# Transformer layers with gated feed-forward, mixture of experts and causal attention

A Trainium2 kernel in raw Bass, and a series of changes to it. Each change is traced through the code, then its result is given.

On the host, `Order` models the engine clocks from `TAKES` and lays out one list, `order.steps`; `tensor`, `vector`, `scalar`, `gpsimd` and `sync` each walk that list and emit their own share of every step. Steps pass data through SBUF buffers and the eight PSUM banks of `PSA`, and semaphores order them: a step waits for its sources, and `emptied` waits until the last reader of a bank or buffer has finished. `Once` leaves out a wait whose count the same engine has already waited for. Where the model sees an idle stretch on the tensor engine, `fill` inserts a `keep` step, whose matmuls on `IDB` write an unused bank that nobody reads. From `mark` on, the tensor engine runs one of two bodies, chosen by `FI`: with or without the `WL` terms.

## The inputs

The reference program's inputs, by name, type and shape:

~~~text
L0_attn_x: float32 [16, 256, 128]
L0_attn_W_theta: float32 [32, 128]
L0_attn_W_phi: float32 [32, 128]
L0_attn_W_g: float32 [128, 128]
L0_ffn_w1_w: float32 [512, 128]
L0_ffn_w1_s: float32 [512]
L0_ffn_w2_w: float32 [512, 128]
L0_ffn_w2_s: float32 [512]
L0_ffn_h1_w: float32 [512, 512]
L0_ffn_h1_s: float32 [512]
L0_ffn_h2_w: float32 [512, 512]
L0_ffn_h2_s: float32 [512]
L0_ffn_w3_w: float32 [128, 512]
L0_ffn_w3_s: float32 [128]
L1_attn_W_Q: float32 [128, 128]
L1_attn_W_K: float32 [128, 128]
L1_attn_W_V: float32 [128, 128]
L1_attn_W_O: float32 [128, 128]
L1_ffn_Wr: float32 [8, 128]
L1_ffn_A: float32 [8, 64, 128]
L1_ffn_Bw: float32 [8, 128, 64]
~~~

## The kernel

This version passes the check below. Parts that the changes do not touch are left out, as marked.

~~~python
from contextlib import ExitStack
from dataclasses import dataclass, field
import numpy as np
import concourse.bass as bass
from concourse import mybir
F32 = mybir.dt.float32
F32R = mybir.dt.float32r
BF16 = mybir.dt.bfloat16
ALU = mybir.AluOpType
ACT = mybir.ActivationFunctionType
AX = mybir.AxisListType.X
NB = 16
S = 256
D = 128
HID = 512
NC = 8
TC = 512
NH = 16
DHEAD = 8
EPS = 1e-5
NEG = -1.0e30
SCALE = float(1.0 / np.sqrt(np.float32(DHEAD)))
PARTS = [(0, 1024), (1024, 3072), (3072, 5632)]
@dataclass
class Step:
    name: str
    n: int
    c: int = 0
    j: int = 0
    h: int = 0
    u: int = 0
    g: int = 0
    s: int = 0
    kind: str = ""
    b: int = 0
    b2: int = 0
    i: int = 0
    x: int = 0
    emptied: list = field(default_factory=list)
    emptied2: list = field(default_factory=list)
# ... lines 41 to 44 left out
TAKES = {
    "weights": [("V", 2.0, 2.1)], "scan": [("A", 1.9, 2.0)], "second_parts": [("V", 0.6, 0.6)],
    "flag": [("P", 0.1, 0.2), ("V", 0.1, 0.15)], "mark": [("P", 0.1, 0.1)],
    "stat": [("V", 1.39, 1.48)], "power": [("G", 1.02, 1.03)], "scaled": [("V", 0.07, 0.15)],
    "norm": [("V", 0.51, 0.6), ("G", 1.54, 1.57)], "norm_a": [("A", 1.54, 1.65)],
    "xtf": [("P", 0.36, 0.6), ("A", 0.48, 0.59), ("V", 0.6, 0.69)], "xta": [("P", 0.36, 0.6), ("A", 0.48, 0.59)],
    "xtp": [("P", 0.36, 0.6), ("A", 0.48, 0.59)],
    "up": [("P", 0.92, 1.07)], "silu": [("A", 0.57, 0.68)], "mul": [("V", 0.66, 0.75)],
    "split": [("A", 0.49, 0.6), ("V", 0.6, 0.69)], "hid": [("P", 0.92, 1.07)], "gelu": [("A", 0.69, 0.66)],
    "down": [("P", 0.92, 1.07)], "y": [("A", 0.57, 0.67)], "back": [("P", 0.37, 0.6), ("V", 0.6, 0.68)],
    "theta": [("P", 0.98, 1.05), ("A", 0.48, 0.57)], "phi": [("P", 0.44, 0.71), ("A", 0.32, 0.43)],
# ... lines 56 to 59 left out
    "qk": [("P", 0.95, 1.02), ("V", 1.9, 2.05)], "turned": [("G", 1.23, 1.27)],
    "cast0": [("A", 0.52, 0.62), ("S", 0.95, 0.95), ("D", 2.5)], "rest0": [("G", 1.11, 1.16)],
    "cast1": [("A", 0.52, 0.62), ("S", 0.95, 0.95), ("D", 2.5)],
    "rest1": [("G", 1.12, 1.16), ("S", 0.95, 0.95), ("D", 2.3)], "reloc": [("S", 2.95, 2.95), ("D", 3.6)],
    "value": [("P", 0.83, 1.05), ("A", 0.48, 0.59)], "vexp": [("A", 0.31, 0.41)], "ones": [("G", 2.64, 2.7)],
    "pass1": [("P", 0.35, 0.51), ("V", 0.868, 0.95)], "peak": [("V", 0.88, 1.0)],
    "max_out": [("P", 0.22, 0.29), ("V", 0.2, 0.27), ("S", 1.18, 1.18), ("D", 3.2)],
    "pass2": [("P", 0.18, 0.34), ("A", 0.69, 0.81), ("G", 0.59, 0.63)],
    "weigh": [("P", 0.79, 0.86), ("A", 0.27, 0.38)], "ot_out": [("S", 0.45, 0.45), ("D", 6.6)],
    "vl_in": [("S", 1.12, 1.12), ("D", 3.7)], "recip": [("V", 1.66, 1.74)], "norm_out": [("G", 0.68, 0.72)],
    "proj": [("P", 0.64, 0.71), ("V", 0.33, 0.41)], "store": [("S", 0.9, 0.9)], "sel": [("S", 0.5, 0.5)],
    "spread": [("P", 3.6, 3.8), ("V", 2.15, 2.3)],
}
HOPS = {"P": 0.06, "V": 0.04, "A": 0.04, "G": 0.08, "S": 0.05}
BESIDE = ("norm",)
KINDS = {"up": "r", "hid": "r", "down": "r", "pass1": "h", "pass2": "h"}
TABLES = {"silu": "silu", "gelu": "gelu", "pass2": "exp"}
AHEAD = 0.0
KEPT = 4
QUEUED = 1.5
LEAD = 14
FILLED = 0.65
QUEUE = [(0, 0), (0, 1), (0, 2)] + [(p, c - 3 * p) for c in range(3, NC) for p in (0, 1)] + [(1, 5), (1, 6), (1, 7)]
class Ring:
    def __init__(self, ids):
        self.ids, self.i = list(ids), -1
        self.free = {k: [] for k in self.ids}
    def get(self, order):
        while True:
            for k in range(len(self.ids)):
                i = self.ids[(self.i + 1 + k) % len(self.ids)]
                free = self.free[i]
                if free is not None and order.left(free) <= order.clock["P"] + AHEAD:
                    self.i = self.ids.index(i)
                    self.free[i] = None
                    return i, free
            yield
class Order:
    def __init__(self):
        self.steps, self.count = [], {}
        self.clock = dict.fromkeys("PVAGS", 0.0)
        self.lnr = Ring(range(3))
        self.xtr = Ring(range(2))
        self.sr = Ring((6, 7))
        self.gr = Ring(range(3))
        self.l0r = Ring(range(1))
        self.moer = Ring(range(2))
        self.xpr = Ring(range(2))
        self.rope = Ring(range(1))
        self.yr = Ring(range(1))
        self.bank = [[] for _ in range(6)]
        self.jobs = []
        self.l0_done = set()
        self.queue = list(QUEUE)
        self.ups = 0
        self.last_down = {}
        self.dead = []
        self.first = None
        self.turn = {"prep": 0, "reloc": 0, "peaks": 0, "probs": 0}
        self.qfree = [None] * KEPT
        self.vfree = [None] * KEPT
        self.otfree = [[], []]
        self.vcfree = [[], []]
        self.hmfree = []
        self.pbfree = [[], [], [], []]
        self.outs = [0] * NC
        self.table = self.pe = ""
        self.idle_from = 0.0
        self.lay()
    def put(self, name, **k):
        n = self.count.get(name, 0)
        self.count[name] = n + 1
        st = Step(name, n, **k)
        self.steps.append(st)
        src = list(st.src) if isinstance(st.src, (list, tuple)) else [st.src]
        if name in ("hid", "down"):
            src = src[st.x:st.x + 2]
        ready = max([s.at["A"] if s.name in ("cast0", "cast1") else s.done for s in src if s is not None]
                    + [self.left(st.emptied)])
        later = self.left(st.emptied2)
        t = ready
        for i, (eng, us, *way) in enumerate(TAKES[name]):
            if eng == "D":
                t += us
                continue
            if eng == "P":
                kind = KINDS.get(name, "f")
                self.clock["P"] += 0.08 * (kind != "h" and self.pe == "h")
                self.pe = kind
            if eng == "A":
                table = "gelu" if name == "tanh" and self.table == "silu" else TABLES.get(name, self.table)
                self.clock["A"] += 1.29 * (table != self.table)
                self.table = table
            if i or name == "up":
                t = max(t, later - 0.45 * (name == "up"))
            s0 = max((ready if name in BESIDE else t) + HOPS[eng], self.clock[eng])
            if eng == "P":
                self.fill(s0)
                self.idle_from = s0 + us
            self.note(eng, s0, s0 + us, name)
            self.clock[eng] = s0 + us
            t = st.at[eng] = s0 + way[0]
        st.done = max([t] + [st.at[e] for e in st.at if name in BESIDE])
        return st
    def fill(self, t):
        free = {b: f for b, f in [*enumerate(self.bank), *self.sr.free.items()] if f}
        if not free or not self.count.get("mark"):
            return
        b = min(free, key=lambda b: self.left(free[b]))
        n = int((t - max(self.idle_from, self.left(free[b]) + 0.06) - 0.15) * FILLED / 0.06)
        if n > 1:
            self.note("P", max(self.idle_from, self.left(free[b]) + 0.06), max(self.idle_from, self.left(free[b]) + 0.06) + 0.06 * n, "keep")
            k = self.count.get("keep", 0)
            self.count["keep"] = k + 1
            self.steps.insert(-1, Step("keep", k, x=n, b=b, emptied=free[b]))
    def note(self, eng, a, z, name):
        pass
    def left(self, steps):
        return max([s.at["A"] if s.name == "pass2" else s.at["V"] - 0.25 if s.name == "logit" else s.done
                    for s in steps or []] + [0.0])
    def add(self, prio, job):
        self.jobs.append((prio, len(self.steps), job))
    def run(self):
        while self.jobs:
            n = len(self.steps)
            self.jobs.sort(key=lambda j: (j[0]() if callable(j[0]) else j[0], j[1]))
            for j in list(self.jobs):
                if next(j[2], "end") == "end":
                    self.jobs.remove(j)
                if len(self.steps) > n:
                    break
            else:
                self.clock["P"] += 0.1
                assert self.clock["P"] < 1e4, "no job can go on"
    def until(self, t):
        while self.clock["P"] + AHEAD < t:
            yield
    def single(self):
        while True:
            ok = [b for b in range(6) if self.bank[b] is not None and self.left(self.bank[b]) <= self.clock["P"] + AHEAD]
            if ok:
                b = min(ok, key=lambda b: self.left(self.bank[b]))
                free, self.bank[b] = self.bank[b], None
                return b, free
            yield
    def pair(self, eng):
        while True:
            for b in (4, 2, 0):
                if self.clock[eng] < self.clock["P"] + QUEUED and self.bank[b] is not None and self.bank[b + 1] is not None and self.left(self.bank[b] + self.bank[b + 1]) <= self.clock["P"] + AHEAD:
                    return b
            yield
    def layer_norm(self, kind, c, src):
        i, free = yield from self.lnr.get(self)
        st = self.put("stat", kind=kind, c=c, i=i, emptied=free, src=src)
        yield from self.until(st.done - 0.5)
        st = self.put("power", kind=kind, c=c, i=i, src=st)
        yield from self.until(st.done - 0.3)
        if kind == "n":
            st = self.put("scaled", c=c, i=i, src=st)
        nm = self.put("norm_a" if kind == "n" else "norm", kind=kind, c=c, i=i, src=st)
        yield from self.until(nm.done)
        return i, nm
    def feed(self, s, box):
        p, c = box["ffn"]
        while p and c not in self.l0_done:
            yield
        i, nm = yield from self.layer_norm("f", c, None)
        b, free = yield from self.sr.get(self)
        xt = self.put("xtf", c=c, s=s, i=i, b=b, emptied=free, src=nm)
        self.lnr.free[i] = [xt]
        self.sr.free[b] = [xt]
        box["xt"] = xt
    def next_feed(self, s):
        if not self.queue:
            return None
        box = {"ffn": self.queue.pop(0)}
        self.add(1, self.feed(s, box))
        return box
    def stream(self, s):
        box = self.next_feed(s)
        while box:
            p, c = box["ffn"]
            first = (p, c) == QUEUE[0]
            while "xt" not in box:
                yield
            xt = box["xt"]
            yield from self.until(xt.done)
            parts, last = [], None
            for j in range(4):
# ... lines 249 to 254 left out
                self.bank[b], self.bank[b2] = [si], [h]
                if last is not None:
                    parts.append(self.put("split", c=c, j=j - 1, s=s, g=0, i=last.i, src=last))
                    self.gr.free[last.i] = [parts[-1]]
# ... lines 259 to 302 left out
    def ending(self, p, c, b, mm):
        _, free = yield from self.yr.get(self)
        y = self.put("y", c=c, b=b, src=mm, emptied=free)
        self.bank[b] = [y]
        yield from self.until(y.done)
        b, free = yield from self.sr.get(self)
        bk = self.put("back", c=c, b=b, emptied=free, src=y)
        self.sr.free[b] = [bk]
        self.yr.free[0] = [bk]
        self.add(2, self.first_moe(c, bk) if p else self.attn0(c, bk))
    def normed_T(self, kind, c, src):
        yield from self.until(src.done - 0.5)
        i, nm = yield from self.layer_norm(kind, c, src)
        x, xfree = yield from self.xtr.get(self)
        b, free = yield from self.sr.get(self)
        xt = self.put("xta", c=c, i=i, x=x, b=b, emptied=free, emptied2=xfree, src=nm)
        self.lnr.free[i] = [xt]
        self.sr.free[b] = [xt]
        yield from self.until(xt.done)
        return x, xt
# ... lines 323 to 366 left out
    def first_moe(self, c, src):
        o = yield from self.moe(c, src, "m")
        yield from self.prepare(c, o)
# ... lines 370 to 403 left out
    def opening(self):
        for n in range(KEPT):
            m = 1 if n < 3 else 2
            while len(self.dead) < m:
                yield
            yield from self.until(self.dead[m - 1].done)
            self.qfree[n] = self.vfree[n] = [self.put("ones", i=n, x=m, src=self.dead[m - 1])]
        self.put("sel")
# ... lines 412 to 424 left out
    def lead(self):
        return 5.5 if self.count.get("pass1", 0) < self.count.get("pass2", 0) + LEAD else 6.5
    def peaks(self, u, rl):
        while self.turn["peaks"] != u:
            yield
        yield from self.until(rl.done)
        for i in range(8):
            k = yield from self.pair("V")
            p1 = self.put("pass1", u=u, g=i, src=rl, b=k, emptied=self.bank[k] + self.bank[k + 1])
            self.bank[k] = self.bank[k + 1] = [p1]
            yield
        self.turn["peaks"] += 1
        self.add(3.5, self.maxima(u, p1))
    def maxima(self, u, p1):
        yield from self.until(p1.done - 0.3)
        pk = self.put("peak", u=u, src=p1, emptied=self.hmfree)
        yield from self.until(pk.done)
        b, free = yield from self.sr.get(self)
        mx = self.put("max_out", u=u, b=b, emptied=free, src=pk)
        self.hmfree = [mx]
        self.sr.free[b] = [mx]
        yield from self.until(mx.done)
        self.add(6, self.probs(u, mx))
# ... lines 448 to 472 left out
    def weigh(self, u, g):
        b, free = yield from self.sr.get(self)
        w = self.put("weigh", u=u, g=g, b=b, emptied=free, emptied2=self.otfree[u % 2])
        self.sr.free[b] = [w]
        self.pbfree[2 * g % 4] = self.pbfree[2 * g % 4 + 1] = [w]
        self.last_weigh = w
# ... lines 479 to 506 left out
    def lay(self):
        self.put("weights", j=0)
        self.add(3, self.stream(0))
        self.add(3, self.stream(1))
        self.add(4, self.opening())
        self.run()
class Once:
    def __init__(self, e, seen=None):
        self.e, self.seen = e, dict(seen or {})
    def wait_ge(self, sem, n):
        if n > 0 and self.seen.get(id(sem), 0) < n:
            self.e.wait_ge(sem, n)
            self.seen[id(sem)] = n
def build(nc, I, out):
    order = Order()
    with ExitStack() as ctx:
        def sb(name, shape, dt=F32):
            return ctx.enter_context(nc.sbuf_tensor(name, shape, dt))
        def sem(name):
            return ctx.enter_context(nc.semaphore(name))
        X = sb("X", [128, 32, D])
        IDN = sb("IDN", [128, 128])
        IDB = sb("IDB", [128, 128], BF16)
        IM = sb("IM", [128, 2, 128], BF16)
        MK = sb("MK", [128, 2, 2, 128], BF16)
        SC = sb("SC", [128, 17])
        TH = sb("TH", [128, 32])
        PG = sb("PG", [128, 160])
        WR = sb("WR", [128, 8])
        WQ = sb("WQ", [128, 3, 128])
        WO = sb("WO", [128, 128])
        COS = sb("COS", [128, S])
        SIN = sb("SIN", [128, S])
        MHALF = sb("MHALF", [128, 4])
        ST = sb("ST", [128, 3, 4, 6])
        MV = sb("MV", [128, 3, 4, 2])
        VE = sb("VE", [128, 3, 4])
        RS = sb("RS", [128, 3, 4])
        NR = sb("NR", [128, 3, 4])
        XN = sb("XN", [128, 3, 4, 128])
        XT = sb("XT", [128, 2, TC])
        TOP = sb("TOP", [128, 2, 2, 8])
        WHO = sb("WHO", [128, 2, 2, 8], mybir.dt.uint32)
        BOTH = sb("BOTH", [1, 2, 2, 2], mybir.dt.uint32)
        DF = sb("DF", [128, 2, 2])
        TT = sb("TT", [128, 2, 2])
        GS = sb("GS", [128, 2, 2, 2])
        PT = sb("PT", [128, 8, 128])
        WT = sb("WT", [128, 2, 128])
        WB = sb("WB", [128, 2, 2, 128])
        FL = sb("FL", [128, 3])
        FS = sb("FS", [128, 4])
        FI = sb("FI", [1, 1], mybir.dt.int32)
        Y = sb("Y", [128, TC])
        THT = sb("THT", [32, TC])
        PH = sb("PH", [128, 4, 160])
        MM = sb("MM", [32, 2, 128])
        XP = sb("XP", [128, 2, TC])
        AE = XT[:, 0, :].rearrange("p (k d) -> p k d", k=4)
        BT = XT[:, 1, :].rearrange("p (k d) -> p k d", k=4)
        MASKS = XP[:, 0, :].rearrange("p (k d) -> p k d", k=4)
        RA = sb("RA", [128, 2, TC])
        MX = sb("MX", [128, 2, 3, NH])
        HM = sb("HM", [128, 2, 2, NH], BF16)
        MT = sb("MT", [32, 2, S], BF16)
        def staged(stack, name, shape, dt=F32):
            return stack.enter_context(nc.sbuf_tensor(name, shape, dt))
# ... lines 574 to 576 left out
        VS = sb("VS", [128, 32, 128])
        CB = sb("CB", [128, 2, 3, TC], BF16)
        first = ExitStack()
        XH, XL, PH_, PL_ = {}, {}, {}, {}
# ... lines 581 to 586 left out
        G = staged(first, "G", [128, 3, TC])
        WH = staged(first, "WH", [128, 5632], F32R)
        WL = staged(first, "WL", [128, 5632], F32R)
        first.close()
        QS, KS, VA = {}, {}, {}
# ... lines 592 to 595 left out
        PB = sb("PB", [128, 4, 3, 2, 128])
        OT = [sb(f"OT{n}", [128, 4, S]) for n in range(2)]
        VC = sb("VC", [128, 2, S])
        LC = sb("LC", [128, 2, S])
        SEL = sb("SEL", [128, 8, 128])
        PSA = ctx.enter_context(nc.psum_tensor("PSA", [128, 8, 512], F32))
        DQ = nc.dram_tensor("dq", [NB, 6, 2, 8, 8, S], BF16)
        DKK = nc.dram_tensor("dk", [NB, 6, 2, 8, 8, S], BF16)
        DO = nc.dram_tensor("do", [NB, 4, 32, 4, S], F32)
# ... lines 605 to 634 left out
        def bank(i):
            return PSA[:, i, :]
        def chunk(c):
            return X[:, 4 * c:4 * c + 4, :].rearrange("p a d -> p (a d)")
        def cut(t, k):
            return t[:, TC * k:TC * k + TC]
# ... lines 641 to 646 left out
        for st in order.steps:
            ages[id(st)] = x_age.get(st.c, 0)
            if st.name in ("back", "att0", "expert", "proj"):
                k += 1
                x_age[st.c] = nth_x[id(st)] = k
        def emptied(w, steps):
            for st in steps:
                m = st.n + 1
                if st.name == "xtf":
                    w.wait_ge(v_xl, m)
                elif st.name == "xta":
                    w.wait_ge(a_xt, m)
                elif st.name == "xtp":
                    w.wait_ge(a_xp, m)
                elif st.name == "silu":
                    w.wait_ge(a_silu, m)
                elif st.name == "mul":
                    w.wait_ge(v_h, m)
                elif st.name == "split":
                    w.wait_ge(v_lo, m)
                elif st.name == "y":
                    w.wait_ge(a_y, m)
                elif st.name in ("back", "att0", "expert", "proj"):
                    w.wait_ge(v_x, nth_x[id(st)])
                elif st.name == "flag":
                    w.wait_ge(v_flag, m)
                elif st.name == "theta":
                    w.wait_ge(a_theta, m)
                elif st.name == "phi":
                    w.wait_ge(a_phi, m)
                elif st.name == "pg":
                    w.wait_ge(a_pg, m)
                elif st.name == "logit":
                    w.wait_ge(v_who, 2 * m)
                elif st.name == "table":
                    w.wait_ge(v_table, m)
                elif st.name == "qk":
                    w.wait_ge(v_turn, 3 * m - 1)
                elif st.name == "value":
                    w.wait_ge(a_value, m)
                elif st.name == "max_out":
                    w.wait_ge(v_mt, m)
                elif st.name == "pass1":
                    w.wait_ge(v_mx, m)
                elif st.name == "pass2":
                    w.wait_ge(a_prob, m)
                elif st.name == "weigh":
                    w.wait_ge(a_ot, m)
                elif st.name == "spread":
                    w.wait_ge(v_on, 2)
                else:
                    assert False, st.name
        def wh_done(w, part):
            if part == 0:
                w.wait_ge(v_wh, 1)
            else:
                w.wait_ge(a_wh, part)
        def ffns_dead(w, n):
            for st in order.dead[:n]:
                w.wait_ge(p_down, nth_down[id(st)])
        def tensor(e, w, steps, lo):
            def term(o, col, hi, low, part, first, last):
                e.matmul(o, WH[:, col:col + 128], hi, start=first, stop=False)
                if lo:
                    w.wait_ge(v_wl, part + 1)
                    e.matmul(o, WL[:, col:col + 128], hi, start=False, stop=False)
                return e.matmul(o, WH[:, col:col + 128], low, start=False, stop=last)
            for st in steps:
# ... lines 715 to 726 left out
                elif st.name == "up":
# ... lines 728 to 730 left out
                    emptied(w, st.emptied)
                    term(bank(b), 128 * j, XH[st.s][:, :], XL[st.s][:, :], 0, True, True).then_inc(p_up, 1)
                    emptied(w, st.emptied2)
                    term(bank(st.b2), 512 + 128 * j, XH[st.s][:, :], XL[st.s][:, :], 0, True, True).then_inc(p_up, 1)
                elif st.name == "hid":
                    H, L = PH_[st.s, "ab"[g]], PL_[st.s, "ab"[g]]
# ... lines 737 to 744 left out
                elif st.name == "down":
                    H, L = PH_[st.s, "a"], PL_[st.s, "a"]
# ... lines 747 to 758 left out
                elif st.name == "flag":
                    w.wait_ge(v_sec, 2)
                    w.wait_ge(g_c, 1)
                    emptied(w, st.emptied)
                    e.matmul(PSA[0:1, b, 0:1], FL[:, 0:1], FS[:, 3:4], start=True, stop=True).then_inc(p_flag, 1)
                elif st.name == "theta":
                    w.wait_ge(a_xt, st.src.n + 1)
                    w.wait_ge(s_w[4], n_w4)
                    emptied(w, st.emptied)
                    e.matmul(PSA[0:32, b, :], TH[:, :], XT[:, st.x, :], start=True, stop=True).then_inc(p_theta, 1)
                elif st.name == "phi":
                    emptied(w, st.emptied)
                    for j in range(2):
                        k = 2 * st.h + j
                        t = e.matmul(PSA[:, b, 160 * j:160 * j + 160], XT[:, st.x, 128 * k:128 * k + 128], PG[:, :],
                                     start=True, stop=True)
                    t.then_inc(p_phi, 1)
                elif st.name == "pg":
# ... lines 777 to 784 left out
                elif st.name == "att0":
# ... lines 786 to 788 left out
                    for k in range(4):
                        t = e.matmul(PSA[:, b, 128 * k:128 * k + 128], THT[:, 128 * k:128 * k + 128],
                                     MM[:, k // 2, :], start=True, stop=True)
                    t.then_inc(p_att0, 1)
                elif st.name == "logit":
# ... lines 794 to 796 left out
                    for h in range(2):
                        t = e.matmul(PSA[:, b, 8 * h:8 * h + 8],
                                     XT[:, st.x, 256 * h:256 * h + 1].to_broadcast([128, 128]), WR[:, :],
                                     start=True, stop=True)
                    t.then_inc(p_logit, 1)
                elif st.name == "table":
                    w.wait_ge(s_w[4], n_w4)
                    emptied(w, st.emptied)
                    for k in range(4):
                        R = slice(64 * st.x, 64 * st.x + 64)
                        t = e.matmul(PSA[:, b, 128 * k:128 * k + 128], AE[R, k, :], BT[R, k, :], start=True, stop=True)
                    t.then_inc(p_table, 1)
                elif st.name == "expert":
                    w.wait_ge(g_wb, 4 * st.src.n + 2 * st.h + 2)
                    emptied(w, st.emptied)
                    for k in range(2):
                        m = 256 * st.h + 128 * k
                        t = e.matmul(PSA[:, b, 128 * k:128 * k + 128], XT[:, st.x, m:m + 128], WB[:, st.i, st.h, :],
                                     start=True, stop=True)
                    t.then_inc(p_expert, 1)
                elif st.name == "qk":
                    w.wait_ge(a_xp, st.src.n + 1)
                    w.wait_ge(s_w[4], n_w4)
                    emptied(w, st.emptied)
                    e.matmul(bank(b), WQ[:, g, :], XP[:, st.x, :], start=True, stop=True).then_inc(p_qk, 1)
                elif st.name == "value":
                    emptied(w, st.emptied)
                    for k in range(4):
                        t = e.matmul(PSA[:, b, 128 * k:128 * k + 128], XP[:, st.x, 128 * k:128 * k + 128], WQ[:, 2, :],
                                     start=True, stop=True)
                    t.then_inc(p_value, 1)
                elif st.name == "pass1":
                    K, Q = KS[u % KEPT], QS[u % KEPT]
                    w.wait_ge(s_qs[u % KEPT], 64 * (u // KEPT + 1))
                    w.wait_ge(g_c, 4)
                    emptied(w, st.emptied)
                    for k in range(2):
                        for h in range(2):
                            e.matmul(PSA[:, b + h, 0:384].rearrange("p (t k) -> p t k", t=3)[:, 0::2, 64 * k:128],
                                     IM[64 * h:64 * h + 64, k, :], MK[64 * h:64 * h + 64, k, :, 64 * k:128],
                                     start=(k == 0), stop=False, skip_group_check=True)
                    for h in range(2):
                        e.matmul(PSA[:, b + h, 0:128], Q[64 * h:64 * h + 48, g, 0:128], K[64 * h:64 * h + 48, g, 0:128],
                                 start=False, stop=False, skip_group_check=True)
                    for h in range(2):
                        t = e.matmul(PSA[:, b + h, 128:384], Q[64 * h:64 * h + 48, g, 128:256],
                                     K[64 * h:64 * h + 48, g, :], start=False, stop=True, skip_group_check=True)
                    t.then_inc(p_pass1, 1)
                elif st.name == "keep":
                    w.wait_ge(g_c, 4)
                    emptied(w, st.emptied)
                    for _ in range(st.x):
                        e.matmul(PSA[:, b, 0:128], IDB[:, :], IDB[:, :], start=True, stop=True)
                elif st.name == "max_out":
                    w.wait_ge(v_peak, 3 * st.src.n + 3)
                    emptied(w, st.emptied)
                    T = PSA[0:32, b, 0:128].bitcast(BF16)
                    for k in range(2):
                        t = e.transpose(T[:, 128 * k:128 * k + 128], HM[:, k, :, :].rearrange("p m h -> p (m h)"),
                                        IDB[:, :])
                    t.then_inc(p_max, 1)
                elif st.name == "pass2":
                    K, Q = KS[u % KEPT], QS[u % KEPT]
                    w.wait_ge(s_m[u % KEPT], 32 * (u // KEPT + 1))
                    emptied(w, st.emptied)
                    for k in range(2):
                        for h in range(2):
                            o = PSA[:, b + h, 0:384].rearrange("p (t q) -> p t q", t=3)
                            t = e.matmul(o[:, 1, :] if k else o[:, 0::2, :],
                                         K[64 * h:64 * h + 50, g, 128 * k:128 * k + 128],
                                         Q[64 * h:64 * h + 50, g, 128 * k:256], start=(k == 0), stop=True,
                                         skip_group_check=True)
                    t.then_inc(p_pass2, 1)
                elif st.name == "weigh":
                    V = VA[u % KEPT]
# ... lines 872 to 874 left out
                    for k in range(2):
                        for v in range(4):
                            P = PB[:, (2 * g + v // 2) % 4, :, v % 2, :]
# ... lines 878 to 889 left out
                elif st.name == "proj":
# ... lines 891 to 895 left out
                    for k in range(2):
                        t = e.matmul(PSA[:, b, 128 * k:128 * k + 128], VC[:, u % 2, 128 * k:128 * k + 128], WO[:, :],
                                     start=True, stop=True)
                    t.then_inc(p_proj, 1)
        def vector(e, w):
            for st in order.steps:
# ... lines 902 to 966 left out
                elif st.name == "second_parts":
                    w.wait_ge(a_scan, 3)
                    e.tensor_scalar(FS[:, 0:3], FL[:, :], 0.0, None, ALU.not_equal).then_inc(v_sec, 1)
                    w.wait_ge(v_sec, 1)
                    e.tensor_reduce(FL[:, 0:1], FS[:, 0:3], AX, ALU.max).then_inc(v_sec, 1)
                elif st.name == "flag":
                    w.wait_ge(p_flag, 1)
# ... lines 974 to 979 left out
                elif st.name == "logit":
# ... lines 981 to 983 left out
                    for h in range(2):
                        e.max(TOP[:, i, h, :], PSA[:, b, 8 * h:8 * h + 8]).then_inc(v_top, 1)
                    for h in range(2):
                        w.wait_ge(v_top, 2 * n + h + 1)
# ... lines 988 to 995 left out
                elif st.name == "qk":
# ... lines 997 to 999 left out
                    for k, T in enumerate((COS, SIN)):
                        T = T[:, :].rearrange("p (o s) -> p o s", o=1).to_broadcast([128, 2, S])
# ... lines 1002 to 1005 left out
                elif st.name == "pass1":
                    w.wait_ge(p_pass1, n + 1)
                    e.tensor_reduce(MX[:, u % 2, :, :].rearrange("p t (l g) -> p l t g", l=2)[:, :, :, g],
                                    PSA[:, b:b + 2, 0:384].rearrange("p l (t k) -> p l t k", t=3), AX,
                                    ALU.max).then_inc(v_mx, 1)
                elif st.name == "peak":
                    M = MX[:, u % 2, :, :]
                    w.wait_ge(v_mx, st.src.n + 1)
                    for s in st.emptied:
                        w.wait_ge(p_max, s.n + 1)
                    e.tensor_tensor(M[:, 1, :], M[:, 1, :], M[:, 2, :], ALU.max).then_inc(v_peak, 1)
                    w.wait_ge(v_peak, 3 * n + 1)
                    e.tensor_scalar(HM[:, :, 0, :], M[:, 0:2, :], -1.0, None, ALU.mult).then_inc(v_peak, 1)
# ... lines 1019 to 1036 left out
        def scalar(e, w):
            for st in order.steps:
# ... lines 1039 to 1100 left out
                elif st.name == "xtp":
                    w.wait_ge(p_xtp, n + 1)
                    w.wait_ge(g_c, 4)
                    for s in st.emptied2:
                        w.wait_ge(p_value, s.n + 1)
# ... lines 1106 to 1119 left out
                elif st.name == "vexp":
                    w.wait_ge(a_value, st.src.n + 1)
                    w.wait_ge(g_ones, min(u, KEPT - 1) + 1)
                    for s in st.emptied:
                        if s.name == "weigh":
# ... lines 1125 to 1142 left out
        def gpsimd(e, w):
            e.memset(FS[:, 3:4], 1.0).then_inc(g_c, 1)
            e.memset(MHALF[:, :], -0.5).then_inc(g_c, 1)
            for st in order.steps:
                n, c, i, u, g = st.n, st.c, st.i, st.u, st.g
                if st.name == "power":
                    w.wait_ge(g_c, 2)
                    w.wait_ge(v_stat, 3 * st.src.n + 3)
                    e.tensor_tensor(RS[:, i, :], VE[:, i, :], MHALF[:, :], ALU.pow).then_inc(g_rs, 1)
# ... lines 1152 to 1157 left out
                elif st.name == "mark":
# ... lines 1159 to 1161 left out
                    e.tensor_copy(IM[:, :, :].rearrange("p a q -> p (a q)"),
                                  MASKS[:, 0:2, :].rearrange("p a q -> p (a q)")).then_inc(g_c, 1)
                    for k in range(2):
                        t = e.tensor_copy(MK[:, :, k, :], MASKS[:, 2:4, :])
                    t.then_inc(g_c, 1)
                elif st.name == "ones":
                    ffns_dead(w, st.x)
# ... lines 1169 to 1195 left out
                elif st.name == "pass2":
                    P = PB[:, n % 4, 0:2, :, :].rearrange("p t l q -> p (t l) q")
                    w.wait_ge(a_prob, n + 1)
                    e.affine_select(out=P, in_=P, compare_op=ALU.is_ge, fill=0.0, base=0,
                                    pattern=[[0, 4], [1, 128]], channel_multiplier=-1).then_inc(g_sel, 1)
                elif st.name == "norm_out":
                    w.wait_ge(v_rc, st.src.n + 1)
                    e.tensor_tensor(VC[:, u % 2, :], VC[:, u % 2, :], LC[:, u % 2, :], ALU.mult).then_inc(g_on, 1)
        def sync(e, w):
# ... lines 1205 to 1219 left out
            def spread(st, part):
                for h in range(2):
                    to = (DQ, DKK)[st.g][2 * st.c + h, places[st.g][part]].rearrange("t l w g s -> (l w g) t s")
                    m = to.shape[1]
                    e.dma_start(to, CB[:, st.g, part, S * h:S * h + S].rearrange("p (o s) -> p o s", o=1).to_broadcast(
                        [128, m, S])).then_inc(s_dk[st.c % 2][st.g], 16)
            for st in order.steps:
                n, c, u = st.n, st.c, st.u
                if st.name == "cast0":
# ... lines 1229 to 1236 left out
                elif st.name == "reloc":
                    for side in range(2):
                        w.wait_ge(s_dk[c % 2][side], n_dk * (c // 2 + 1))
                    w.wait_ge(g_ones, min(u, KEPT - 1) + 1)
                    for s in st.emptied:
                        if s.name == "pass2":
                            w.wait_ge(p_pass2, s.n + 1)
                    for T, src in ((KS, DKK), (QS, DQ)):
# ... lines 1245 to 1259 left out
                    for T, r in ((VC, 0), (LC, 8)):
                        e.dma_start(T[:, u % 2, :], DO[u, :, r:r + 8, :, :].rearrange(
                            "v r g t -> v (r g) t")).then_inc(s_vl[u % 2], 16)
                elif st.name == "sel":
                    ffns_dead(w, 2)
                    e.dma_start(SEL[:, :, :], I["sel"]).then_inc(s_sel, 16)
                elif st.name == "store":
                    w.wait_ge(v_x, ages[id(st)])
                    e.dma_start(xout[:, 4 * c:4 * c + 4, :], X[:, 4 * c:4 * c + 4, :]).then_inc(s_out, 16)
            w.wait_ge(s_out, 16 * NC)
        block = ctx.enter_context(nc.Block())
        split = next(i for i, st in enumerate(order.steps) if st.name == "mark")
        @block.sync
        def _(e):
            sync(e, Once(e))
        @block.tensor
        def _(e):
            w = Once(e)
            tensor(e, w, order.steps[:split], True)
            w.wait_ge(v_flag, 1)
            some = e.value_load(FI[0:1, 0:1], min_val=0, max_val=128)
            with e.If(some < 1):
                tensor(e, Once(e, w.seen), order.steps[split:], False)
            with e.Else():
                tensor(e, Once(e, w.seen), order.steps[split:], True)
        @block.vector
        def _(e):
            vector(e, Once(e))
        @block.scalar
        def _(e):
            scalar(e, Once(e))
        @block.gpsimd
        def _(e):
            gpsimd(e, Once(e))
def kernel(**inputs):
    import concourse.bacc as bacc
    from concourse.bass_utils import run_bass_kernel_spmd
    w = {k: np.ascontiguousarray(v) for k, v in inputs.items()}
    T = lambda a: np.ascontiguousarray(a.T)
    def rows(a):
        return np.ascontiguousarray(a.reshape(-1, 128, a.shape[1]).transpose(1, 0, 2).reshape(128, -1))
    arrays = {"x": w["L0_attn_x"]}
    arrays["w5"] = np.concatenate([T(w["L0_ffn_w1_w"]), T(w["L0_ffn_w2_w"]), rows(T(w["L0_ffn_h1_w"])),
                                   rows(T(w["L0_ffn_h2_w"])), rows(T(w["L0_ffn_w3_w"]))], axis=1)
    arrays["sc"] = np.concatenate([w[f"L0_ffn_{n}_s"].reshape(-1, 128).T for n in ("w1", "w2", "h1", "h2", "w3")],
                                  axis=1)
# ... lines 1306 to 1309 left out
    arrays["bt"] = rows(w["L1_ffn_Bw"].transpose(0, 2, 1).reshape(512, 128)).reshape(128, 4, 128)
    order = np.arange(128).reshape(8, 2, 8).transpose(1, 2, 0).reshape(-1)
    q, k = w["L1_attn_W_Q"], w["L1_attn_W_K"]
    arrays["wq"] = np.stack([q[order].T, k[order].T, w["L1_attn_W_V"].T], axis=1)
    arrays["wo"] = w["L1_attn_W_O"].T[np.arange(128).reshape(4, 4, 8).transpose(1, 2, 0).reshape(-1)]
    f32 = np.float32
    arrays["ident"] = np.eye(128, dtype=f32)
    rows2 = np.arange(128).reshape(2, 64)
    both = lambda a: np.concatenate([a[rows2].transpose(1, 0, 2)] * 2, axis=0)
    arrays["masks"] = np.concatenate([both(np.eye(128, dtype=f32)), both(np.triu(np.full((128, 128), NEG, f32), 1))],
                                     axis=1)
# ... lines 1321 to 1326 left out
    ang = np.arange(S, dtype=f32)[:, None] * inv
    d = order % 8
    arrays["cos"] = np.cos(ang).astype(f32)[:, d // 2].T
    arrays["sin"] = (np.sin(ang).astype(f32)[:, d // 2] * np.where(d % 2, f32(-1), f32(1))).T
    arrays = {k: np.ascontiguousarray(v) for k, v in arrays.items()}
    nc = bacc.Bacc("TRN2", target_bir_lowering=False, num_devices=1)
    I = {k: nc.dram_tensor(f"in_{k}", v.shape, mybir.dt.from_np(v.dtype), kind="ExternalInput").ap()
         for k, v in arrays.items()}
    out = nc.dram_tensor("out_0", (NB, S, D), F32, kind="ExternalOutput").ap()
    build(nc, I, out)
    r = run_bass_kernel_spmd(nc, [{f"in_{k}": v for k, v in arrays.items()}], core_ids=[0])
    return r.results[0]["out_0"]
~~~

## The check

Each version is built for the chip and then run in the instruction-level simulator with its race detector on. The run must end, and the outputs must be finite and agree with the reference within bounds. A version can fail by a data race (a PSUM bank conflict among them), a semaphore race, a deadlock, NaN or inf, wrong values, a read of memory that it has not written, or a refusal by the build. The simulator fills memory that was never written with NaN and refuses most reads of bytes that still belong to an earlier tile.

## Change 1, to the kernel above

~~~diff
--- before.py
+++ after.py
@@ -124,7 +124,7 @@
         self.pbfree = [[], [], [], []]
         self.outs = [0] * NC
         self.table = self.pe = ""
-        self.idle_from = 0.0
+        self.idle_from, self.spare = 0.0, None
         self.lay()
     def put(self, name, **k):
         n = self.count.get(name, 0)
@@ -159,19 +159,16 @@
             self.note(eng, s0, s0 + us, name)
             self.clock[eng] = s0 + us
             t = st.at[eng] = s0 + way[0]
+        if name in ("pass1", "pass2") and len(self.dead) == 2:
+            self.spare = st.b
         st.done = max([t] + [st.at[e] for e in st.at if name in BESIDE])
         return st
     def fill(self, t):
-        free = {b: f for b, f in [*enumerate(self.bank), *self.sr.free.items()] if f}
-        if not free or not self.count.get("mark"):
-            return
-        b = min(free, key=lambda b: self.left(free[b]))
-        n = int((t - max(self.idle_from, self.left(free[b]) + 0.06) - 0.15) * FILLED / 0.06)
-        if n > 1:
-            self.note("P", max(self.idle_from, self.left(free[b]) + 0.06), max(self.idle_from, self.left(free[b]) + 0.06) + 0.06 * n, "keep")
+        n = int((t - self.idle_from - 0.3) * FILLED / 0.06)
+        if n > 3 and self.spare is not None:
             k = self.count.get("keep", 0)
             self.count["keep"] = k + 1
-            self.steps.insert(-1, Step("keep", k, x=n, b=b, emptied=free[b]))
+            self.steps.insert(-1, Step("keep", k, x=n, b=self.spare))
     def note(self, eng, a, z, name):
         pass
     def left(self, steps):
~~~

The `keep` matmuls now go to `self.spare`, the bank `b` of the latest `pass1` or `pass2` step, with no `emptied` list, and still write `PSA[:, b, 0:128]` with `start=True`. Two things are to be checked: whether the scores in that bank have been read before a `keep` overwrites them, and whether every later user of the bank is ordered after the `keep` writes.

A `pass1` step ends with `t.then_inc(p_pass1, 1)`. DVE waits `w.wait_ge(p_pass1, n + 1)`, reduces `PSA[:, b:b + 2, 0:384]`, and only then raises `v_mx`. `put` records this same `b` in `self.spare` when it places the step, once `self.dead` holds two steps, and `fill` sets a `keep` behind it at the next modelled PE gap of about 0.67 or more. A `pass1` costs PE 0.35 and DVE 0.868, so PE runs ahead of the reductions.

The `keep` carries an empty list, so `emptied(w, st.emptied)` waits for nothing, and `pass1` had already waited for `g_c` 4. PE therefore writes columns 0:128 while DVE still reads 0:384 of that bank. The Trainium skill, "PSUM — Partial Sum Buffer", calls two engines in one bank and quadrant a collision with wrong data, and here the scores themselves are overwritten.

Matmuls complete in program order by the same page, so a later owner's increment also covers the `keep`. The reduction relies on the earlier `p_pass1` increment, which does not, so the write and the read race.

Verdict: it fails with a data race.

Result: the version failed with a data race.

~~~text
PsumBankConflict: PSUM bank conflict (core 0): DVE READ(PSA) and the earlier PE WRITE(PSA) both use PSUM bank 4, partitions 0-31, and nothing orders them: the earlier instruction is PE instruction #1852 and engine DVE is only synchronized with PE instructions through #1829. Two engines may not access one 2048-byte PSUM bank within the same 32-partition quadrant at the same time, reads included and whether or not their bytes overlap (here partitions 0-127 on PE and 0-127 on DVE): the bank is one single-ported RAM per partition and the hardware does not arbitrate. On trn2 the NEFF runs to completion and NRT reports TRAINIUM_NC_ERROR_TYPE_PSUM_COLLISION (NRT_EXEC_COMPLETED_WITH_ERR, code 1004), a colliding read can return corrupted data and a colliding Activation or DVE write is mostly dropped; measured for every pairing of a PE write, an Activation read or write and a DVE read or write in one block, clean across quadrants and across banks. Order the two with a semaphore wait, or put them on different banks. (neuron-cc's scheduler fences such pairs, in a pass concourse does not run; Tile serializes the accesses to each PSUM bank.)
[cut]
~~~

## Change 2, to the kernel above

This one passes the check and is taken as given; a later change starts from it.

~~~diff
--- before.py
+++ after.py
@@ -124,7 +124,7 @@
         self.pbfree = [[], [], [], []]
         self.outs = [0] * NC
         self.table = self.pe = ""
-        self.idle_from = 0.0
+        self.idle_from, self.spare = 0.0, None
         self.lay()
     def put(self, name, **k):
         n = self.count.get(name, 0)
@@ -162,16 +162,11 @@
         st.done = max([t] + [st.at[e] for e in st.at if name in BESIDE])
         return st
     def fill(self, t):
-        free = {b: f for b, f in [*enumerate(self.bank), *self.sr.free.items()] if f}
-        if not free or not self.count.get("mark"):
-            return
-        b = min(free, key=lambda b: self.left(free[b]))
-        n = int((t - max(self.idle_from, self.left(free[b]) + 0.06) - 0.15) * FILLED / 0.06)
-        if n > 1:
-            self.note("P", max(self.idle_from, self.left(free[b]) + 0.06), max(self.idle_from, self.left(free[b]) + 0.06) + 0.06 * n, "keep")
+        n = int((t - self.idle_from - 0.3) * FILLED / 0.06)
+        if n > 3 and self.spare is not None:
             k = self.count.get("keep", 0)
             self.count["keep"] = k + 1
-            self.steps.insert(-1, Step("keep", k, x=n, b=b, emptied=free[b]))
+            self.steps.insert(-1, Step("keep", k, x=n, b=self.spare))
     def note(self, eng, a, z, name):
         pass
     def left(self, steps):
@@ -843,10 +838,8 @@
                                      K[64 * h:64 * h + 48, g, :], start=False, stop=True, skip_group_check=True)
                     t.then_inc(p_pass1, 1)
                 elif st.name == "keep":
-                    w.wait_ge(g_c, 4)
-                    emptied(w, st.emptied)
                     for _ in range(st.x):
-                        e.matmul(PSA[:, b, 0:128], IDB[:, :], IDB[:, :], start=True, stop=True)
+                        e.matmul(PSA[:, b, 384:512], IDB[:, :], IDB[:, :], start=True, stop=True, skip_group_check=True)
                 elif st.name == "max_out":
                     w.wait_ge(v_peak, 3 * st.src.n + 3)
                     emptied(w, st.emptied)
~~~

## Change 3, on top of change 2

This one passes the check and is taken as given; a later change starts from it.

~~~diff
--- before.py
+++ after.py
@@ -78,7 +78,6 @@
 KEPT = 4
 QUEUED = 1.5
 LEAD = 14
-FILLED = 0.65
 QUEUE = [(0, 0), (0, 1), (0, 2)] + [(p, c - 3 * p) for c in range(3, NC) for p in (0, 1)] + [(1, 5), (1, 6), (1, 7)]
 class Ring:
     def __init__(self, ids):
@@ -124,7 +123,6 @@
         self.pbfree = [[], [], [], []]
         self.outs = [0] * NC
         self.table = self.pe = ""
-        self.idle_from, self.spare = 0.0, None
         self.lay()
     def put(self, name, **k):
         n = self.count.get(name, 0)
@@ -153,20 +151,11 @@
             if i or name == "up":
                 t = max(t, later - 0.45 * (name == "up"))
             s0 = max((ready if name in BESIDE else t) + HOPS[eng], self.clock[eng])
-            if eng == "P":
-                self.fill(s0)
-                self.idle_from = s0 + us
             self.note(eng, s0, s0 + us, name)
             self.clock[eng] = s0 + us
             t = st.at[eng] = s0 + way[0]
         st.done = max([t] + [st.at[e] for e in st.at if name in BESIDE])
         return st
-    def fill(self, t):
-        n = int((t - self.idle_from - 0.3) * FILLED / 0.06)
-        if n > 3 and self.spare is not None:
-            k = self.count.get("keep", 0)
-            self.count["keep"] = k + 1
-            self.steps.insert(-1, Step("keep", k, x=n, b=self.spare))
     def note(self, eng, a, z, name):
         pass
     def left(self, steps):
@@ -837,9 +826,6 @@
                         t = e.matmul(PSA[:, b + h, 128:384], Q[64 * h:64 * h + 48, g, 128:256],
                                      K[64 * h:64 * h + 48, g, :], start=False, stop=True, skip_group_check=True)
                     t.then_inc(p_pass1, 1)
-                elif st.name == "keep":
-                    for _ in range(st.x):
-                        e.matmul(PSA[:, b, 384:512], IDB[:, :], IDB[:, :], start=True, stop=True, skip_group_check=True)
                 elif st.name == "max_out":
                     w.wait_ge(v_peak, 3 * st.src.n + 3)
                     emptied(w, st.emptied)
~~~

## Change 4, to the kernel above

~~~diff
--- before.py
+++ after.py
@@ -842,11 +842,6 @@
                         t = e.matmul(PSA[:, b + h, 128:384], Q[64 * h:64 * h + 48, g, 128:256],
                                      K[64 * h:64 * h + 48, g, :], start=False, stop=True, skip_group_check=True)
                     t.then_inc(p_pass1, 1)
-                elif st.name == "keep":
-                    w.wait_ge(g_c, 4)
-                    emptied(w, st.emptied)
-                    for _ in range(st.x):
-                        e.matmul(PSA[:, b, 0:128], IDB[:, :], IDB[:, :], start=True, stop=True)
                 elif st.name == "max_out":
                     w.wait_ge(v_peak, 3 * st.src.n + 3)
                     emptied(w, st.emptied)
~~~

The change removes the `keep` branch from `tensor`, with its waits and matmuls, while `fill` continues to insert `keep` steps into `order.steps`. Two things are to be checked: whether every engine's walk over `order.steps` accepts a `keep` step for which it has no branch, and whether each later tensor step makes the waits it needs on `g_c` and on the readers of its bank.

`fill` still inserts `Step("keep", ...)`, and the diff touches `tensor` alone, so the other four walks meet the list they met before. In `tensor` the chain of names ends with `elif st.name == "proj":` and has no `else`. A `keep` matches nothing there and emits no wait and no matmul. The removed matmuls had no `then_inc`, and `count["keep"]` numbers only `keep` steps, so the counts that other steps wait for stay equal.

`Once` skips a wait for a count above zero only if `seen` holds that count or a higher one, and `keep` now records nothing, so later steps issue their own. `pass1` has `w.wait_ge(g_c, 4)` and `emptied(w, st.emptied)`. `max_out` reads `IDB` behind its unit's `pass1` steps, so `g_c` 4 is already passed.

Bank state does not hang on `keep` either. `pass1` and `pass2` begin each bank with `start=(k == 0)`, and by the Trainium skill, "PSUM — Partial Sum Buffer", such a first matmul clears the whole bank's written-bits in its quadrants.

Verdict: it passes the check.

Result: the version passed the check.

## Change 5, on top of change 3

~~~diff
--- before.py
+++ after.py
@@ -1257,10 +1257,10 @@
             tensor(e, w, order.steps[:split], True)
             w.wait_ge(v_flag, 1)
             some = e.value_load(FI[0:1, 0:1], min_val=0, max_val=128)
-            with e.If(some < 1):
+            with e.If(some > 0):
+                tensor(e, Once(e, w.seen), order.steps[split:], True)
+            with e.Else():
                 tensor(e, Once(e, w.seen), order.steps[split:], False)
-            with e.Else():
-                tensor(e, Once(e, w.seen), order.steps[split:], True)
         @block.vector
         def _(e):
             vector(e, Once(e))
~~~

The change tests `some > 0` in place of `some < 1` and exchanges the two bodies, so the `True` call of `tensor` is now traced first. Two things are to be checked: whether each value that `FI` can hold selects the same `lo` argument as before, and whether both bodies start from the waits recorded in `w.seen` ahead of the branch.

`second_parts` turns `FL` into zeros and ones with `ALU.not_equal` and keeps their maximum per partition. The `flag` matmul multiplies that column by `FS[:, 3:4]`, which Pool set to 1.0, so the sum over 128 partitions is a whole number from 0 to 128. `FI` is int32, and `value_load` states the same range. Before, 0 met `some < 1` and took `False`, while 1 to 128 took `True`. Now 1 to 128 meet `some > 0` and take `True`, and 0 falls to the `Else` with `False`. Each value selects the same argument.

Ahead of the branch, `w` records the waits of `order.steps[:split]` and `v_flag`. Each body builds its own `Once(e, w.seen)`, and `dict(seen or {})` copies. Waits on `v_wl` traced first in the `True` body therefore stay out of the `False` body's record.

In `term`, `lo` adds one wait and one matmul without an increment. The increment sits on the returned last matmul, so either body raises `p_up` equally often.

Verdict: it passes the check.

Result: the version passed the check.

## Change 6, on top of change 4

~~~diff
--- before.py
+++ after.py
@@ -124,7 +124,7 @@
         self.pbfree = [[], [], [], []]
         self.outs = [0] * NC
         self.table = self.pe = ""
-        self.idle_from = 0.0
+        self.idle_from, self.spare = 0.0, None
         self.lay()
     def put(self, name, **k):
         n = self.count.get(name, 0)
@@ -159,6 +159,8 @@
             self.note(eng, s0, s0 + us, name)
             self.clock[eng] = s0 + us
             t = st.at[eng] = s0 + way[0]
+        if name in ("pass1", "pass2") and len(self.dead) == 2:
+            self.spare = st.b
         st.done = max([t] + [st.at[e] for e in st.at if name in BESIDE])
         return st
     def fill(self, t):
@@ -842,6 +844,9 @@
                         t = e.matmul(PSA[:, b + h, 128:384], Q[64 * h:64 * h + 48, g, 128:256],
                                      K[64 * h:64 * h + 48, g, :], start=False, stop=True, skip_group_check=True)
                     t.then_inc(p_pass1, 1)
+                elif st.name == "keep":
+                    for _ in range(st.x):
+                        e.matmul(PSA[:, b, 384:512], IDB[:, :], IDB[:, :], start=True, stop=True, skip_group_check=True)
                 elif st.name == "max_out":
                     w.wait_ge(v_peak, 3 * st.src.n + 3)
                     emptied(w, st.emptied)
~~~

`put` now records the bank of late `pass1` and `pass2` steps in `self.spare`, and a `keep` branch returns that writes `PSA[:, b, 384:512]` without waits, with `b` still chosen by `fill`. Two things are to be checked: whether the steps in `st.emptied` have finished with bank `b` when `keep` writes it, and whether `IDB` has been written before the first `keep` reads it.

`fill` picks the bank with the smallest `self.left(free[b])`, which is a time of the host model. The semaphore order came from `emptied(w, st.emptied)`, for example `a_silu` for a bank left by `silu`. The returned branch makes no such call, and columns 384:512 do not help, because the Trainium skill, "PSUM — Partial Sum Buffer", counts collisions by bank and quadrant. A bank whose reader PE has not waited for is therefore unprotected; `self.spare` is set, but `fill` never reads it.

The kernel's `keep` read only `IDB` and waited `w.wait_ge(g_c, 4)` for it. Pool's memsets of `FS` and `MHALF` raise `g_c` to 2; the copies into `IM` and `MK` under `mark` bring 3 and 4. PE's `flag` waits for 1, and of the printed `tensor` branches only `pass1` still waits for 4.

`put` counts `mark` before calling `fill`, so `keep` steps can appear from `mark` on, far ahead of any `pass1`. The first one reads `IDB` with no order against Pool's work under `mark`. This race comes before the bank fault: it strikes at the operand, whichever bank is chosen.

Verdict: it fails with a data race.

Result: the version failed with a data race.

~~~text
RaceCondition: Single-core race (core 0)
READ(IDB) without proper synchronization with prior op WRITE(IDB) which is Pool instruction #17, but this READ is only synchronized with Pool instructions through #14.
Prior Instruction I-16888 :  PL TensorCopy wait:S[s_w0]>=32 out=[dt.bfloat16@IDB_set:[[128, 128], [1, 128]]] in=[dt.float32@IDN_set:[[128, 128], [1, 128]]] 
Current Instruction I-620 :  PE Matmult out=[dt.float32@PSA_set+384:[[4096, 128], [1, 128]]] in=[dt.bfloat16@IDB_set:[[128, 128], [1, 128]], dt.bfloat16@IDB_set:[[128, 128], [1, 128]]] start_tensor_calc=True stop_tensor_calc=True tile_size=(128, 128) tile_position=(0, 0) 
~~~
